# A change to a kernel

A Trainium2 kernel in Tile for eight cores. Each change is traced through the code before it is run; then its result is given, and at the end why.

## The inputs

From the reference program:

~~~python
kernel_name = 'mk_seq_postln_d1_jaxref_r8_c03fac'
~~~

The reference program's inputs, by name, type and shape, before any split over the cores:

~~~text
L0_attn_x: bfloat16 [1, 2048, 128]
L0_attn_Wq: bfloat16 [128, 128]
L0_attn_Wk: bfloat16 [128, 128]
L0_attn_Wv: bfloat16 [128, 256]
L0_attn_Wg: bfloat16 [128, 256]
L0_attn_Wgk1: bfloat16 [128, 16]
L0_attn_Wgk2: bfloat16 [16, 128]
L0_attn_bgk2: bfloat16 [128]
L0_attn_Wo: bfloat16 [256, 128]
L0_attn_g_norm_weight: bfloat16 [64]
L0_ffn_Wr: bfloat16 [128, 8]
L0_ffn_br: bfloat16 [8]
L0_ffn_W1: bfloat16 [8, 128, 512]
L0_ffn_b1: bfloat16 [8, 512]
L0_ffn_W2: bfloat16 [8, 512, 128]
L0_ffn_b2: bfloat16 [8, 128]
~~~

## The kernel

This version passes the check below.

~~~python
from contextlib import ExitStack
import concourse.bass as bass
from concourse import mybir
from concourse.masks import make_identity
ACT = mybir.ActivationFunctionType
OP = mybir.AluOpType
BF = mybir.dt.bfloat16
F32 = mybir.dt.float32
U16 = mybir.dt.uint16
ET = mybir.EngineType
def input_shard_spec():
    return {"L0_attn_x": (None, ("core_a", "core_b", "hbm"), None)}
def kernel(tc, ins, outs):
    nc = tc.nc
    PE, DV, SC, GP, SY = nc.tensor, nc.vector, nc.scalar, nc.gpsimd, nc.sync
    x, out = ins["L0_attn_x"], outs[0]
    def sync_dep(frm, to, why):
        tc.add_manual_dep(frm.ins, to.ins.name, mybir.DependencyInfo(mybir.DependencyClass.Sync, mybir.DependencyReason.DATA), reason=why)
    with tc.sbuf_pool(name="sb", bufs=1) as sb, tc.sbuf_pool(name="wk", bufs=4) as wk, tc.psum_pool(name="psd", bufs=1) as psd, tc.psum_pool(name="ps", bufs=7) as psp:
        def T(shape, dt, name):
            return sb.tile(shape, dt, name=name)
        def PS(shape, dt=F32, name="p"):
            return psp.tile(shape, dt, name=name, tag="ps")
        SC.preload_act_table_set("natural_log_exp_and_others")
        xn = T([128, 2, 128], BF, "xn")
        SY.dma_start(out=xn[:], in_=x[0].rearrange("(p t) d -> p t d", t=2))
        wg1 = T([128, 16], BF, "wg1")
        SC.dma_start(out=wg1[:], in_=ins["L0_attn_Wgk1"][:, :])
        wg2 = T([17, 128], BF, "wg2")
        SY.dma_start(out=wg2[0:16, :], in_=ins["L0_attn_Wgk2"][:, :])
        SC.dma_start(out=wg2[16:17, :], in_=ins["L0_attn_bgk2"][:].unsqueeze(0))
        wkv = T([128, 384], BF, "wkv")
        SY.dma_start(out=wkv[:, 0:128], in_=ins["L0_attn_Wk"][:, :])
        SY.dma_start(out=wkv[:, 128:384], in_=ins["L0_attn_Wv"][:, :])
        wq = T([128, 128], BF, "wq")
        SY.dma_start(out=wq[:], in_=ins["L0_attn_Wq"][:, :])
        wg = T([128, 256], BF, "wg")
        SY.dma_start(out=wg[:], in_=ins["L0_attn_Wg"][:, :])
        wo = T([128, 2, 128], BF, "wo")
        SY.dma_start(out=wo[:], in_=ins["L0_attn_Wo"].rearrange("(j p) d -> p j d", p=128))
        w1 = T([128, 8, 512], BF, "w1")
        w2 = T([128, 8, 4, 128], BF, "w2")
        w1d = ins["L0_ffn_W1"].rearrange("e d h -> d e h")
        w2d = ins["L0_ffn_W2"].rearrange("e (p c) d -> p e c d", c=4)
        SY.dma_start(out=w1[:, 0:4], in_=w1d[:, 0:4])
        gw = T([128, 1], BF, "gw")
        for j in range(2):
            SY.dma_start(out=gw[64 * j:64 * j + 64, :], in_=ins["L0_attn_g_norm_weight"][:].unsqueeze(1))
        wr = T([128, 8], BF, "wr")
        SY.dma_start(out=wr[:], in_=ins["L0_ffn_Wr"][:, :])
        br = T([128, 8], BF, "br")
        SY.dma_start(out=br[:], in_=ins["L0_ffn_br"][:].unsqueeze(0).broadcast_to([128, 8]))
        b1 = T([128, 8, 4], BF, "b1")
        SY.dma_start(out=b1[:], in_=ins["L0_ffn_b1"].rearrange("e (p c) -> p e c", c=4))
        b2 = T([8, 128], BF, "b2")
        SY.dma_start(out=b2[:], in_=ins["L0_ffn_b2"][:, :])
        late = [SY.dma_start(out=w2[:, 0:4], in_=w2d[:, 0:4]),
                SY.dma_start(out=w2[:, 4:8], in_=w2d[:, 4:8]),
                SY.dma_start(out=w1[:, 4:8], in_=w1d[:, 4:8])]
        idb = T([128, 128], BF, "idb")
        U = T([128, 128], BF, "U")
        Cx = T([128, 144], BF, "Cx")
        woT = T([128, 2, 128], BF, "woT")
        xtp = T([128, 2, 128], BF, "xtp")
        nlst, lst = T([128, 128], BF, "nlst"), T([128, 128], BF, "lst")
        nones, ones = T([128, 128], BF, "nones"), T([128, 128], BF, "ones")
        r1 = T([17, 256], BF, "r1")
        hm = T([128, 4, 64], BF, "hm")
        cm = T([128, 8, 4, 16], BF, "cm")
        at = [T([128, 8, 4, 16], BF, f"at{t}") for t in range(2)]
        one1 = T([1, 128], F32, "one1")
        big = T([1, 16], F32, "big")
        lt8, st8 = T([8, 8], F32, "lt8"), T([8, 8], F32, "st8")
        bo = T([128, 128], BF, "bo")
        io8 = T([128, 8], F32, "io8")
        wos = T([128, 2, 144], BF, "wos")
        MA = T([128, 512], BF, "MA")
        MB = T([128, 4, 128], BF, "MB")
        MAk = MA[:, 0:256].rearrange("p (i j) -> p i j", i=4)
        zd = T([128, 512], BF, "zd")
        pdum = psd.tile([128, 512], F32, name="pdum")
        msgt = T([1, 128], F32, "msgt")
        msg = T([128, 64], BF, "msg")
        evt = T([8, 128], F32, "evt")
        every = T([128, 8, 64], BF, "every")
        def tril(m, op, val, pat, base=0, mul=1):
            GP.memset(m[:], val)
            GP.affine_select(out=m[:], in_=m[:], pattern=pat, compare_op=op, fill=0.0, base=base, channel_multiplier=mul)
        def warm(*ns):
            for n in ns:
                PE.matmul(pdum[:, 0:n], lhsT=zd[:, 0:128], rhs=zd[:, 0:n], start=True, stop=True)
        def exp16(o, i):
            SC.activation(o, i, ACT.Exp, scale=-1.0 / 16)
        def mb_cols(i):
            n = 16 * (i + 5)
            DV.tensor_tensor(MB[:, i, 0:n], U[:, 16 * i + 71:16 * i + 72].broadcast_to([128, n]), U[:, 0:n], OP.subtract)
        with tc.manual_schedule(engines={ET.PE, ET.Activation, ET.DVE, ET.Pool}):
            make_identity(nc, idb[:])
            tril(U, OP.is_ge, 1.0, [[1, 128]], mul=-1)
            GP.memset(r1[:], 1.0)
            exchange = ExitStack()
            cc = exchange.enter_context(tc.collective(replica_groups=[list(range(8))], shared_outs=[evt[:], every[:]], sems=2))
            tril(nlst, OP.is_gt, -1.0, [[-1, 128]])
            GP.memset(nones[:], -1.0)
            GP.memset(big[:, 0:8], 0.0)
            GP.memset(big[:, 8:16], 1.0e6)
            tril(lt8, OP.is_gt, 1.0, [[-1, 8]])
            tril(st8, OP.is_gt, 1.0, [[1, 8]], mul=-1)
            tril(lst, OP.is_gt, 1.0, [[-1, 128]])
            GP.memset(ones[:], 1.0)
            GP.memset(one1[:], 1.0)
            GP.memset(hm[:], 0.0)
            for h in range(4):
                GP.memset(hm[32 * h:32 * h + 32, h, :], 1.0)
            tril(cm, OP.is_ge, 1.0, [[16, 8], [0, 4], [1, 16]], mul=-1)
            GP.memset(bo[:], 0.0)
            GP.memset(bo[0:64, 0:64], 1.0 / 64)
            GP.memset(bo[64:128, 64:128], 1.0 / 64)
            GP.tensor_scalar(Cx[:, 0:128], idb[:], -1.0 / 128, None, OP.add)
            GP.iota(io8[:], pattern=[[1, 8]], base=0, channel_multiplier=0, allow_small_or_imprecise_dtypes=True)
            pid = SC.partition_id()
            tri = T([8, 8], F32, "tri")
            bigr = T([1, 8], F32, "bigr")
            DV.memset(zd[:], 0.0)
            DV.memset(MA[:, 0:256], 0.0)
            DV.memset(MB[:], 0.0)
            for t in range(2):
                DV.memset(at[t][:], 0.0)
            for i in range(3):
                mb_cols(i)
            warm(512, 512, 512, 256)
            px = [PS([128, 128], BF, name=f"px{t}") for t in range(2)]
            for t in range(2):
                PE.transpose(px[t][:], xn[:, t, :], idb[:])
            warm(128, 128, 128, 64)
            xt = T([128, 128, 2], BF, "xt")
            xtf = xt[:].rearrange("d p t -> d (p t)")
            DV.tensor_copy(xt[:, :, 0], px[0][:])
            SC.copy(xt[:, :, 1], px[1][:])
            pr = [PS([16, 128], name=f"pr{b}") for b in range(2)]
            for b in range(2):
                PE.matmul(pr[b][:], lhsT=wg1[:], rhs=xtf[:, 128 * b:128 * b + 128], start=True, stop=True)
            warm(128, 128, 128, 64)
            mb_cols(3)
            DV.tensor_copy(MA[:, 384:512], U[:])
            DV.tensor_copy(r1[0:16, 0:128], pr[0][:])
            SC.copy(r1[0:16, 128:256], pr[1][:])
            pz = PS([128, 2, 128], name="pz")
            for b in range(2):
                PE.matmul(pz[:, b, :], lhsT=r1[:, 128 * b:128 * b + 128], rhs=wg2[:], start=True, stop=True)
            for i in range(4):
                n = 16 * (i + 1)
                DV.tensor_tensor(MAk[:, i, 0:n], U[:, 16 * i + 7:16 * i + 8].broadcast_to([128, n]), U[:, 0:n], OP.subtract)
            DV.tensor_tensor(MA[:, 256:384].rearrange("p (i j) -> p i j", i=8), U[:].rearrange("p (i j) -> p i j", i=8),
                             U[:, 7::16].unsqueeze(2).broadcast_to([128, 8, 16]), OP.subtract)
            za = T([128, 2, 128], F32, "za")
            zab = T([128, 2, 128], BF, "zab")
            zm = T([128, 2, 128], BF, "zm")
            SC.activation(tri[:], lt8[:], ACT.Copy, scale=st8[:, bass.ds(pid, 1)])
            SC.copy(bigr[:], big[:, bass.ds(8 - pid, 8)])
            SC.activation(za[:], pz[:], ACT.Abs)
            SC.activation(za[:], za[:], ACT.Exp, scale=-1.0)
            SC.activation(zab[:], za[:], ACT.Ln, bias=1.0)
            DV.tensor_scalar(zm[:], pz[:], -160.0, 0.0, OP.max, OP.min)
            pkv = [PS([128, 384], name=f"pkv{b}") for b in range(2)]
            kv = T([128, 2, 384], BF, "kv")
            for b in range(2):
                PE.matmul(pkv[b][:], lhsT=xtf[:, 128 * b:128 * b + 128], rhs=wkv[:], start=True, stop=True)
            DV.tensor_copy(kv[:, 0, :], pkv[0][:])
            prv = PS([128, 2, 128], name="prv")
            prv2 = PS([128, 128], name="prv2")
            def sums(src, l, o, last):
                kw = dict(start=False, stop=last, skip_group_check=True)
                PE.matmul(prv[:, 0, :], lhsT=l[:], rhs=src[:, 0, :], **kw)
                PE.matmul(prv[:, 1, :], lhsT=l[:], rhs=src[:, 1, :], **kw)
                PE.matmul(prv[:, 0, :], lhsT=o[:], rhs=src[:, 1, :], **kw)
            PE.matmul(prv[:].rearrange("p a b -> p (a b)"), lhsT=zd[:, 0:128], rhs=zd[:, 0:256], start=True, stop=True)
            pk = PS([128, 256], name="pk")
            PE.matmul(pk[:], lhsT=wkv[:, 0:128], rhs=xtf, start=True, stop=True)
            sums(zm, nlst, nones, False)
            PE.matmul(prv2[:], lhsT=nlst[:], rhs=zm[:, 0, :], start=True, stop=False)
            pq = PS([128, 256], name="pq")
            PE.matmul(pq[:], lhsT=wq[:], rhs=xtf, start=True, stop=True)
            sums(zab, lst, ones, True)
            PE.matmul(prv2[:], lhsT=lst[:], rhs=zab[:, 0, :], start=False, stop=True)
            sp = T([128, 2, 128], BF, "sp")
            DV.tensor_tensor(sp[:], zab[:], zm[:], OP.subtract)
            SC.copy(kv[:, 1, :], pkv[1][:])
            erv = T([128, 3, 128], BF, "erv")
            exp16(erv[:, 0:2, :], prv[:])
            kr = T([128, 3, 128], BF, "kr")
            kt = T([128, 256], BF, "kt")
            qs = T([128, 256], BF, "qs")
            SCL = 32.0 ** -0.5
            DV.tensor_copy(kt[:, 0:128], pk[:, 0:128])
            DV.tensor_scalar(qs[:, 0:128], pq[:, 0:128], SCL, None, OP.mult)
            def mm_M(t, part):
                p = PS([128, 512], name=f"pM{t}{part}")
                PE.matmul(p[:], lhsT=sp[:, t, :], rhs=(MB[:].rearrange("p a b -> p (a b)") if part else MA[:]), start=True, stop=True)
                return p
            pM00 = mm_M(0, 0)
            ptot = PS([1, 128], name="ptot")
            for b in range(2):
                PE.matmul(ptot[:], lhsT=ones[:, 0:1], rhs=sp[:, b, :], start=(b == 0), stop=(b == 1))
            DV.tensor_tensor(kr[:, 0:2, :], erv[:, 0:2, :], kv[:, :, 0:128], OP.mult)
            DV.tensor_copy(msgt[:], ptot[:])
            DV.tensor_copy(kt[:, 128:256], pk[:, 128:256])
            pM01 = mm_M(0, 1)
            pS = PS([128, 64], name="pS")
            for b in range(2):
                for h in range(4):
                    PE.matmul(pS[32 * h:32 * h + 32, :], lhsT=kr[:, b, 32 * h:32 * h + 32], rhs=kv[:, b, 128 + 64 * h:192 + 64 * h],
                              start=(b == 0), stop=(b == 1), tile_position=(0, 32 * h))
            DV.tensor_copy(msg[:], pS[:])
            DV.tensor_scalar(qs[:, 128:256], pq[:, 128:256], SCL, None, OP.mult)
            s0, s1 = cc.sems
            inc0 = cc.remote_dma_broadcast_einops(evt[:], msgt[:], remote_sem=s0, repeat="R p f -> S (R p) f")
            inc1 = cc.remote_dma_broadcast_einops(every[:], msg[:], remote_sem=s1, repeat="R p f -> S p R f")
            cc.wait_inc(s0, inc0, acquire=[evt[:]])
            cc.wait_inc(s1, inc1, acquire=[every[:]])
            exchange.close()
            eA = [T([128, 512], BF, f"eA{t}") for t in range(2)]
            eB = [T([128, 4, 128], BF, f"eB{t}") for t in range(2)]
            qh = [T([128, 8, 16], BF, f"qh{t}") for t in range(2)]
            qbd = [T([128, 8, 4, 16], BF, f"qbd{t}") for t in range(2)]
            khe = [T([128, 4, 64], BF, f"khe{t}") for t in range(2)]
            kho = [T([128, 4, 128], BF, f"kho{t}") for t in range(2)]
            stb = T([128, 4, 64], BF, "stb")
            qi = T([128, 128], BF, "qi")
            qc = T([128, 256], BF, "qc")
            po = [PS([128, 2, 128], name=f"po{t}") for t in range(2)]
            def ex(t, p0, p1):
                exp16(eA[t][:], p0[:])
                exp16(eB[t][:].rearrange("p a b -> p (a b)"), p1[:])
            def q_hat(t):
                DV.tensor_tensor(qh[t][:].rearrange("p a b -> p (a b)"), qs[:, 128 * t:128 * t + 128], eA[t][:, 256:384], OP.mult)
            def q_bd(t, eng):
                eng.tensor_tensor(qbd[t][:], qh[t][:].unsqueeze(2).broadcast_to([128, 8, 4, 16]), hm[:, :, 0:16].unsqueeze(1).broadcast_to([128, 8, 4, 16]), OP.mult)
            def k_hat(t):
                DV.tensor_tensor(khe[t][:], eA[t][:, 0:256].rearrange("p (i j) -> p i j", i=4), kt[:, 128 * t:128 * t + 64].unsqueeze(1).broadcast_to([128, 4, 64]), OP.mult)
                DV.tensor_tensor(kho[t][:], eB[t][:], kt[:, 128 * t:128 * t + 128].unsqueeze(1).broadcast_to([128, 4, 128]), OP.mult)
            def scores(t):
                p = PS([128, 8, 4, 16], name=f"pat{t}")
                PE.matmul(p[64:128, 0:4].rearrange("p a b c -> p (a b c)"), lhsT=zd[:, 0:64], rhs=zd[:, 0:256], start=True, stop=True)
                for i in range(4):
                    PE.matmul(p[0:64, i], lhsT=khe[t][:, i, :], rhs=qbd[t][:, i], start=True, stop=True)
                for i in range(4):
                    PE.matmul(p[:, 4 + i], lhsT=kho[t][:, i, :], rhs=qbd[t][:, 4 + i], start=True, stop=True)
                return p
            def select(t, pat):
                DV.copy_predicated(at[t][:], cm[:].bitcast(U16), pat[:])
            def half(t, b):
                return po[t][:].rearrange("p j (i B I b) -> p j i B I b", i=4, B=2, b=2)[:, :, :, b]
            def perm(ap):
                return ap.rearrange("p (a i b t) -> p t i a b", i=4, b=2, t=2)
            def intra(b):
                for t in range(2):
                    for h in range(4):
                        h0 = 64 * (h % 2)
                        PE.matmul(half(t, b)[h0:h0 + 64, h // 2], lhsT=kv[:, b, 128 + 64 * h:192 + 64 * h],
                                  rhs=at[b][:, :, h, :].rearrange("p I (i b t) -> p t i I b", i=4, b=2)[:, t], start=False, stop=False, skip_group_check=True)
            ex(0, pM00, pM01)
            exp16(erv[:, 2, :], prv2[:])
            pM10 = mm_M(1, 0)
            pM11 = mm_M(1, 1)
            ex(1, pM10, pM11)
            pg = PS([128, 2, 2, 128], name="pg")
            for j in range(2):
                for t in range(2):
                    PE.matmul(pg[:, t, j, :], lhsT=wg[:, 128 * j:128 * j + 128], rhs=perm(xtf)[:, t], start=True, stop=True)
            pg = pg[:].rearrange("p t j n -> p t (j n)")
            for t in range(2):
                PE.matmul(po[t][:].rearrange("p a b -> p (a b)"), lhsT=zd[:, 0:128], rhs=zd[:, 0:256], start=True, stop=True)
            q_hat(0)
            k_hat(0)
            q_bd(0, DV)
            GP.tensor_tensor(kr[:, 2, :], erv[:, 2, :], kv[:, 0, 0:128], OP.mult)
            warm(256, 256)
            q_hat(1)
            q_bd(1, DV)
            k_hat(1)
            pw = PS([128, 8], name="pw")
            PE.matmul(pw[:], lhsT=one1[:], rhs=bigr[:], start=True, stop=False)
            PE.matmul(pw[:], lhsT=evt[:], rhs=tri[:], start=False, stop=True)
            GP.tensor_tensor(qi[:], qs[:, 128:256], eA[1][:, 384:512], OP.mult)
            GP.tensor_tensor(qc[:, 0:128], qs[:, 0:128], eA[0][:, 384:512], OP.mult)
            pats0 = scores(0)
            pwo = PS([128, 264], name="pwo")
            for j in range(2):
                PE.matmul(pwo[:, 128 * j:128 * j + 128], lhsT=wo[:, j, :], rhs=idb[:], start=True, stop=True)
            PE.matmul(pwo[:, 256:264], lhsT=Cx[:, 0:128], rhs=wr[:], start=True, stop=True)
            pP = PS([128, 64], name="pP")
            for h in range(4):
                PE.matmul(pP[32 * h:32 * h + 32, :], lhsT=kr[:, 2, 32 * h:32 * h + 32], rhs=kv[:, 0, 128 + 64 * h:192 + 64 * h],
                          start=True, stop=True, tile_position=(0, 32 * h))
            pats1 = scores(1)
            got = PE.matmul(pdum[0:64, 0:64], lhsT=every[:, 7, :], rhs=every[:, 0, :], start=True, stop=True)
            ws = T([128, 8], F32, "ws")
            NDG = 6
            dg = T([128, NDG, 128], BF, "dg")
            wev = T([128, 8 - NDG, 64], BF, "wev")
            sP = T([128, 64], BF, "sP")
            sg = T([128, 2, 256], F32, "sg")
            sgb = T([128, 2, 256], BF, "sgb")
            gt = T([128, 2, 256], BF, "gt")
            SC.activation(sg[:], pg, ACT.Relu, bias=40.0)
            exp16(ws[:], pw[:])
            SC.activation(sg[:], sg[:], ACT.Exp, scale=-1.0, bias=40.0)
            SC.copy(sP[:], pP[:])
            for s in range(NDG, 8):
                SC.activation(wev[:, s - NDG, :], every[:, s, :], ACT.Copy, scale=ws[:, s:s + 1])
            SC.activation(sg[:], sg[:], ACT.Ln, bias=1.0)
            SC.activation(sgb[:], sg[:], ACT.Exp, scale=-1.0)
            GP.affine_select(out=dg[:], in_=ws[:, 0:NDG].unsqueeze(2).broadcast_to([128, NDG, 128]), pattern=[[0, NDG], [-1, 128]], compare_op=OP.is_equal, fill=0.0, base=0, channel_multiplier=1)
            GP.tensor_tensor(stb[:], sP[:].unsqueeze(1).broadcast_to([128, 4, 64]), hm[:], OP.mult)
            GP.tensor_tensor(qc[:, 128:256], qi[:], eA[0][:, 511:512].broadcast_to([128, 128]), OP.mult)
            select(0, pats0)
            warm(256)
            psi = PS([128, 64], name="psi")
            for s in range(8):
                if s < NDG:
                    PE.matmul(psi[:], lhsT=dg[:, s, :], rhs=every[:, s, :], start=(s == 0), stop=False)
                else:
                    PE.matmul(psi[:], lhsT=idb[:], rhs=wev[:, s - NDG, :], start=False, stop=(s == 7))
            intra(0)
            sin = T([128, 4, 64], BF, "sin")
            select(1, pats1)
            DV.tensor_tensor(sin[:], psi[:].unsqueeze(1).broadcast_to([128, 4, 64]), hm[:], OP.mult)
            for t in range(2):
                for j in range(2):
                    PE.matmul(half(t, 1)[:, j], lhsT=stb[:, 2 * j:2 * j + 2, :].rearrange("p a b -> p (a b)"), rhs=perm(qi[:])[:, t], start=False, stop=False, skip_group_check=True)
            intra(1)
            DV.tensor_copy(woT[:].rearrange("p j k -> p (j k)"), pwo[:, 0:256])
            DV.tensor_copy(Cx[:, 128:136], pwo[:, 256:264])
            DV.tensor_tensor(Cx[:, 136:144], pwo[:, 256:264], Cx[:, 128:136], OP.subtract)
            for t in range(2):
                for j in range(2):
                    PE.matmul(po[t][:, j, :], lhsT=sin[:, 2 * j:2 * j + 2, :].rearrange("p a b -> p (a b)"), rhs=perm(qc[:])[:, t], start=False, stop=True, skip_group_check=True)
            pwc = PS([128, 2, 136], name="pwc")
            for j in range(2):
                PE.matmul(pwc[:, j, :], lhsT=woT[:, j, :], rhs=Cx[:, 0:136], start=True, stop=True)
                PE.matmul(pwc[:, j, 128:136], lhsT=woT[:, j, :], rhs=Cx[:, 136:144], start=False, stop=True, skip_group_check=True)
            DV.tensor_tensor(gt[:], sgb[:], pg, OP.mult)
            DV.tensor_scalar(wos[:, :, 0:136], pwc[:], gw[:], None, OP.mult)
            GP.tensor_copy(xtp[:].rearrange("d t (i a b) -> d t i a b", i=4, b=2), xt[:].rearrange("d (a i b) t -> d t i a b", i=4, b=2))
            for d in late:
                sync_dep(d, got, "weights behind the state exchange")
            WIDE = ((0, 1), (1, 1), (3, 1), (4, 1), (5, 1), (7, 1))
            nb1 = T([128, 8, 4], F32, "nb1")
            b1z = T([128, 2 * len(WIDE), 8], BF, "b1z")
            GP.tensor_scalar(nb1[:], b1[:], -1.0, None, OP.mult)
            GP.memset(b1z[:], 0.0)
            for k, (e, c2) in enumerate(WIDE):
                GP.tensor_copy(b1z[:, 2 * k:2 * k + 2, e], b1[:, e, 2 * c2:2 * c2 + 2])
            gtt = gt[:].rearrange("p t (j n) -> p t j n", j=2)
            sq = [T([128, 2, 128], BF, f"sq{t}") for t in range(2)]
            og = [T([128, 2, 128], BF, f"og{t}") for t in range(2)]
            of = [T([128, 2, 128], BF, f"of{t}") for t in range(2)]
            rs = [T([128, 2, 128], BF, f"rs{t}") for t in range(2)]
            pms = [PS([128, 256], name=f"pms{t}") for t in range(2)]
            pa = [PS([128, 144], name=f"pa{t}") for t in range(2)]
            px1 = [PS([128, 128], BF, name=f"px1{t}") for t in range(2)]
            x1 = T([128, 2, 128], F32, "x1")
            x1n = T([128, 2, 128], BF, "x1n")
            x1b = T([128, 2, 128], BF, "x1b")
            sqj = T([128, 2, 128], BF, "sqj")
            ss = T([128, 2], F32, "ss")
            rr = T([128, 2], F32, "rr")
            scr = T([128, 2, 8], F32, "scr")
            mx = T([128, 2, 8], F32, "mx")
            ix = T([128, 2, 8], mybir.dt.uint32, "ix")
            ww = T([128, 2], F32, "ww")
            ed = T([128, 2], F32, "ed")
            we = T([128, 2, 8], F32, "we")
            wt2 = T([128, 2, 8], F32, "wt2")
            web = T([128, 2, 8], BF, "web")
            wtb = T([8, 2, 128], BF, "wtb")
            acc = T([128, 2, 128], F32, "acc")
            bb = T([128, 2, 128], F32, "bb")
            cen = T([128, 2, 128], F32, "cen")
            b2c = T([8, 128], BF, "b2c")
            fin = T([128, 256], BF, "fin")
            st62 = T([128, 2, 6], F32, "st62")
            mv2 = T([128, 2, 2], F32, "mv2")
            rr2 = T([128, 2], F32, "rr2")
            hb, py, ph, ty = [None] * 8, [None] * 8, {}, {}
            psc = pdum[:, 0:16].rearrange("p (t e) -> p t e", t=2)
            pwt = pdum[0:8, 0:256].rearrange("p (t n) -> p t n", t=2)
            pbc = pdum[0:8, 256:384]
            pbb = pdum[:, 256:512].rearrange("p (t d) -> p t d", t=2)
            def w1p(e, c2):
                if hb[e] is None:
                    hb[e] = wk.tile([128, 4, 256], BF, name="hb")
                p = ph[e, c2] = PS([128, 2, 256], name="ph")
                for k2 in range(2):
                    PE.matmul(p[:, k2, :], lhsT=w1[:, e, 2 * c2 + k2::4], rhs=x1bf, start=True, stop=True)
            def ev_act(e, c2, ks=(0, 1)):
                for k2 in ks:
                    c = 2 * c2 + k2
                    SC.activation(hb[e][:, c, :], ph[e, c2][:, k2, :], ACT.Relu, bias=b1[:, e, c:c + 1])
            def ev_dve(e, c2):
                assert (e, c2) in WIDE
                c = slice(2 * c2, 2 * c2 + 2)
                DV.tensor_tensor(hb[e][:, c, :], ph[e, c2][:], nb1[:, e, c].unsqueeze(2).broadcast_to([128, 2, 256]), OP.max)
            def ffn2(e):
                if e < 4:
                    if e % 2 == 0:
                        py[e] = PS([128, 2, 2, 128], name="py")
                        py[e], py[e + 1] = py[e][:, 0], py[e][:, 1]
                else:
                    py[e] = PS([128, 2, 128], name="py")[:]
                for t in range(2):
                    for c in range(4):
                        PE.matmul(py[e][:, t, :], lhsT=hb[e][:, c, 128 * t:128 * t + 128], rhs=w2[:, e, c, :], start=(c == 0), stop=(c == 3))
            def scale(e):
                y = ty[e] = wk.tile([128, 2, 128], F32, name="ty")
                DV.tensor_tensor(y[:], py[e], we[:, :, e:e + 1].broadcast_to([128, 2, 128]), OP.mult)
            def comb(e, first=None):
                if e not in ty:
                    scale(e)
                GP.tensor_tensor(acc[:], (first if first is not None else acc)[:], ty[e][:], OP.add)
            def comb_dve(e):
                for t in range(2):
                    DV.scalar_tensor_tensor(acc2[:, t, :], py[e][:, t, :], we[:, t, e:e + 1], acc2[:, t, :], OP.mult, OP.add)
            def score(t, part):
                c = 128 + 8 * part
                DV.scalar_tensor_tensor(scr[:, t, :], pa[t][:, c:c + 8], rr[:, t:t + 1], scr[:, t, :] if part else br[:], OP.mult, OP.add)
            def top2():
                for t in range(2):
                    DV.max(mx[:, t, :], scr[:, t, :])
                DV.tensor_tensor(ed[:], mx[:, :, 1], mx[:, :, 0], OP.subtract)
            def top2_index():
                for t in range(2):
                    DV.max_index(ix[:, t, :], mx[:, t, :], scr[:, t, :])
                for k, w_ in ((0, we), (1, wt2)):
                    DV.tensor_tensor(w_[:], io8[:].unsqueeze(1).broadcast_to([128, 2, 8]), ix[:, :, k:k + 1].broadcast_to([128, 2, 8]), OP.is_equal)
            def weights():
                DV.tensor_scalar(ww[:], ed[:], 1.0, None, OP.add)
                DV.tensor_tensor(wt2[:], wt2[:], ed[:].unsqueeze(2).broadcast_to([128, 2, 8]), OP.mult)
                DV.reciprocal(ww[:], ww[:])
                DV.tensor_tensor(we[:], we[:], wt2[:], OP.add)
                DV.tensor_tensor(we[:], we[:], ww[:].unsqueeze(2).broadcast_to([128, 2, 8]), OP.mult)
                GP.tensor_copy(web[:], we[:])
            def bias_const():
                PE.matmul(pbc, lhsT=idb[0:8, 0:8], rhs=b2[:], start=True, stop=False)
                for k in range(len(WIDE)):
                    e, c2 = WIDE[k]
                    for k2 in range(2):
                        PE.matmul(pbc, lhsT=b1z[:, 2 * k + k2, :], rhs=w2[:, e, 2 * c2 + k2, :], start=False, stop=(k == len(WIDE) - 1 and k2 == 1))
            def bias2():
                for t in range(2):
                    PE.matmul(pwt[:, t, :], lhsT=web[:, t, :], rhs=idb[:], start=True, stop=True)
                SC.copy(wtb[:], pwt)
            def bias2_mm():
                for t in range(2):
                    PE.matmul(pbb[:, t, :], lhsT=wtb[:, t, :], rhs=b2c[:], start=True, stop=True)
            def bias2_add():
                DV.tensor_tensor(bb[:], x1[:], pbb, OP.add)
            SC.activation(sq[0][:], po[0][:], ACT.Square)
            SC.activation(sq[1][:], po[1][:], ACT.Square)
            DV.tensor_tensor(og[0][:], gtt[:, 0], po[0][:], OP.mult)
            DV.tensor_tensor(og[1][:], gtt[:, 1], po[1][:], OP.mult)
            for t in range(2):
                PE.matmul(pms[t][:], lhsT=bo[:], rhs=sq[t][:].rearrange("p a b -> p (a b)"), start=True, stop=True)
            for t in range(2):
                PE.matmul(pa[t][:], lhsT=xtp[:, t, :], rhs=Cx[:], start=True, stop=False)
            warm(512, 512)
            DV.scalar_tensor_tensor(wos[:, :, 136:144], pwc[:, :, 128:136], gw[:], wos[:, :, 128:136], OP.mult, OP.subtract)
            for t in range(2):
                SC.activation(pms[t][:], pms[t][:], ACT.Ln, bias=1e-5)
            for t in range(2):
                SC.activation(rs[t][:].rearrange("p a b -> p (a b)"), pms[t][:], ACT.Exp, scale=-0.5)
                DV.tensor_tensor(of[t][:], og[t][:], rs[t][:], OP.mult)
                for j in range(2):
                    PE.matmul(pa[t][:], lhsT=of[t][:, j, :], rhs=wos[:, j, :], start=False, stop=(j == 1))
                if t == 0:
                    warm(256)
            warm(512)
            bias_const()
            for t in range(2):
                SC.activation(sqj[:, t, :], pa[t][:, 0:128], ACT.Square, accum_out=ss[:, t:t + 1])
            SC.activation(rr[:], ss[:], ACT.Ln, scale=1.0 / 128, bias=1e-5)
            SC.activation(rr[:], rr[:], ACT.Exp, scale=-0.5)
            DV.tensor_scalar(x1n[:, 0, :], pa[0][:, 0:128], rr[:, 0:1], None, OP.mult)
            SC.activation(x1n[:, 1, :], pa[1][:, 0:128], ACT.Copy, scale=rr[:, 1:2])
            for t in range(2):
                PE.transpose(px1[t][:], x1n[:, t, :], idb[:])
            score(0, 0)
            score(1, 0)
            score(0, 1)
            DV.tensor_copy(x1b[:, 0, :], px1[0][:])
            SC.copy(b2c[:], pbc)
            SC.copy(x1b[:, 1, :], px1[1][:])
            x1bf = x1b[:].rearrange("p a b -> p (a b)")
            score(1, 1)
            top2()
            for t in range(2):
                SC.activation(x1[:, t, :], pa[t][:, 0:128], ACT.Copy, scale=rr[:, t:t + 1])
            w1p(0, 0)
            ev_act(0, 0)
            w1p(0, 1)
            ev_dve(0, 1)
            SC.activation(ed[:], ed[:], ACT.Exp)
            w1p(1, 0)
            ev_act(1, 0)
            w1p(1, 1)
            top2_index()
            ev_dve(1, 1)
            w1p(2, 0)
            ev_act(2, 0)
            weights()
            w1p(2, 1)
            ev_act(2, 1)
            ffn2(0)
            w1p(3, 1)
            ev_dve(3, 1)
            w1p(3, 0)
            ev_act(3, 0)
            ffn2(1)
            w1p(4, 1)
            ev_dve(4, 1)
            bias2()
            w1p(4, 0)
            ev_act(4, 0)
            scale(0)
            scale(1)
            GP.tensor_tensor(acc[:], ty[0][:], ty[1][:], OP.add)
            ffn2(2)
            w1p(5, 0)
            ev_act(5, 0)
            bias2_mm()
            bias2_add()
            GP.tensor_tensor(acc[:], acc[:], bb[:], OP.add)
            ffn2(3)
            comb(2)
            comb(3)
            w1p(5, 1)
            ev_dve(5, 1)
            w1p(6, 0)
            ev_act(6, 0)
            ffn2(4)
            scale(4)
            acc2 = ty[4]
            w1p(7, 1)
            ev_dve(7, 1)
            w1p(6, 1)
            ev_act(6, 1)
            ffn2(5)
            w1p(7, 0)
            ev_act(7, 0)
            comb_dve(5)
            for t in range(2):
                DV.tensor_tensor(acc[:, t, :], acc2[:, t, :], acc[:, t, :], OP.add)
            acc2 = acc
            ffn2(6)
            comb_dve(6)
            py7 = [PS([128, 128], name=f"py7{t}") for t in range(2)]
            for t in range(2):
                for c in (2, 3, 0, 1):
                    PE.matmul(py7[t][:], lhsT=hb[7][:, c, 128 * t:128 * t + 128], rhs=w2[:, 7, c, :], start=(c == 2), stop=(c == 1))
                DV.scalar_tensor_tensor(acc[:, t, :], py7[t][:], we[:, t, 7:8], acc[:, t, :], OP.mult, OP.add)
            for t in range(2):
                DV.bn_stats(st62[:, t, :], acc[:, t, :])
            for t in range(2):
                DV.bn_aggr(mv2[:, t, :], st62[:, t, :])
            SC.activation(rr2[:], mv2[:, :, 1], ACT.Ln, bias=1e-5)
            SC.activation(rr2[:], rr2[:], ACT.Exp, scale=-0.5)
            for t in range(2):
                DV.tensor_scalar(cen[:, t, :], acc[:, t, :], mv2[:, t, 0:1], None, OP.subtract)
            DV.tensor_scalar(fin[:, 0:128], cen[:, 0, :], rr2[:, 0:1], None, OP.mult)
            SC.activation(fin[:, 128:256], cen[:, 1, :], ACT.Copy, scale=rr2[:, 1:2])
        ev = [T([128, 512], BF, f"ev{i}") for i in range(4)]
        od = out[0].rearrange("(q i b) d -> i q (b d)", i=4, b=4)
        with tc.collective(replica_groups=[list(range(8))], shared_outs=[e[:] for e in ev], sems=4) as cc:
            for i in range(4):
                inc = cc.remote_dma_broadcast_einops(ev[i][:], fin[32 * i:32 * i + 32, :], remote_sem=cc.sems[i], repeat="R (a b) f -> S (R a) (b f)", sizes={"b": 2})
                cc.wait_inc(cc.sems[i], inc, acquire=[ev[i][:]])
        for i in range(4):
            SY.dma_start(out=od[i], in_=ev[i][:])
~~~

## The check

Each version is built for the chip and then run in the instruction-level simulator with its race detector on. The run must end, and the outputs must be finite and agree with the reference within bounds. A version can fail by a data race, a semaphore race, a deadlock, NaN or inf, wrong values, a read of memory that it has not written, or a refusal by the build. The simulator fills memory that was never written with NaN and refuses most reads of bytes that still belong to an earlier tile. Tile gives a tile its slot at its first write; tiles of one tag take their slots in the order in which the code first writes them, while other ready work may be reordered; a deadlock over slots is found when the kernel is built. The race detector takes semaphore waits and drains, with what follows from them, as order. Queue order serves between TensorE's matmuls and transposes, except in the row-tile case below; on another engine it does not order a compute instruction's write after an earlier compute instruction's read, whatever the distance. It also counts as data races, when nothing orders them, two engines on one PSUM bank and 32-partition quadrant, reads included; two matmuls from different row tiles of one tiling mode into one bank and quadrant; and two Pool instructions in which different Q7 cores both read or both write the same 16 partitions, the cores being counted from each operand's start partition. A wait on an engine's compute instruction covers its earlier compute instructions. Most reads of SBUF or PSUM bytes last written under another tensor's name are refused, padding included.

## Change 1, to the kernel above

~~~diff
--- before.py
+++ after.py
@@ -279,9 +279,9 @@
             q_hat(1)
             q_bd(1, DV)
             k_hat(1)
-            pw = PS([128, 8], name="pw")
-            PE.matmul(pw[:], lhsT=one1[:], rhs=bigr[:], start=True, stop=False)
-            PE.matmul(pw[:], lhsT=evt[:], rhs=tri[:], start=False, stop=True)
+            pw = PS([128, 16], name="pw")
+            PE.matmul(pw[:, 0:8], lhsT=one1[:], rhs=bigr[:], start=True, stop=False)
+            PE.matmul(pw[:, 0:8], lhsT=evt[:], rhs=tri[:], start=False, stop=True)
             GP.tensor_tensor(qi[:], qs[:, 128:256], eA[1][:, 384:512], OP.mult)
             GP.tensor_tensor(qc[:, 0:128], qs[:, 0:128], eA[0][:, 384:512], OP.mult)
             pats0 = scores(0)
@@ -304,7 +304,7 @@
             sgb = T([128, 2, 256], BF, "sgb")
             gt = T([128, 2, 256], BF, "gt")
             SC.activation(sg[:], pg, ACT.Relu, bias=40.0)
-            exp16(ws[:], pw[:])
+            exp16(ws[:], pw[:, 0:8])
             SC.activation(sg[:], sg[:], ACT.Exp, scale=-1.0, bias=40.0)
             SC.copy(sP[:], pP[:])
             for s in range(NDG, 8):
@@ -332,22 +332,24 @@
             intra(1)
             DV.tensor_copy(woT[:].rearrange("p j k -> p (j k)"), pwo[:, 0:256])
             DV.tensor_copy(Cx[:, 128:136], pwo[:, 256:264])
+            DV.tensor_tensor(gt[:, 0], sgb[:, 0], pg[:, 0], OP.mult)
             DV.tensor_tensor(Cx[:, 136:144], pwo[:, 256:264], Cx[:, 128:136], OP.subtract)
             for t in range(2):
                 for j in range(2):
                     PE.matmul(po[t][:, j, :], lhsT=sin[:, 2 * j:2 * j + 2, :].rearrange("p a b -> p (a b)"), rhs=perm(qc[:])[:, t], start=False, stop=True, skip_group_check=True)
-            pwc = PS([128, 2, 136], name="pwc")
+            wom = T([128, 2], F32, "wom")
             for j in range(2):
-                PE.matmul(pwc[:, j, :], lhsT=woT[:, j, :], rhs=Cx[:, 0:136], start=True, stop=True)
-                PE.matmul(pwc[:, j, 128:136], lhsT=woT[:, j, :], rhs=Cx[:, 136:144], start=False, stop=True, skip_group_check=True)
-            DV.tensor_tensor(gt[:], sgb[:], pg, OP.mult)
-            DV.tensor_scalar(wos[:, :, 0:136], pwc[:], gw[:], None, OP.mult)
+                PE.matmul(pw[:, 8 + j:9 + j], lhsT=woT[:, j, :], rhs=ones[:, 0:1], start=True, stop=True)
+            DV.tensor_scalar(wom[:], pw[:, 8:10], 1.0 / 128, None, OP.mult)
+            DV.tensor_tensor(gt[:, 1], sgb[:, 1], pg[:, 1], OP.mult)
             GP.tensor_copy(xtp[:].rearrange("d t (i a b) -> d t i a b", i=4, b=2), xt[:].rearrange("d (a i b) t -> d t i a b", i=4, b=2))
             for d in late:
                 sync_dep(d, got, "weights behind the state exchange")
             WIDE = ((0, 1), (1, 1), (3, 1), (4, 1), (5, 1), (7, 1))
             nb1 = T([128, 8, 4], F32, "nb1")
             b1z = T([128, 2 * len(WIDE), 8], BF, "b1z")
+            gwf = T([128, 1], F32, "gwf")
+            GP.tensor_copy(gwf[:], gw[:])
             GP.tensor_scalar(nb1[:], b1[:], -1.0, None, OP.mult)
             GP.memset(b1z[:], 0.0)
             for k, (e, c2) in enumerate(WIDE):
@@ -357,6 +359,7 @@
             og = [T([128, 2, 128], BF, f"og{t}") for t in range(2)]
             of = [T([128, 2, 128], BF, f"of{t}") for t in range(2)]
             rs = [T([128, 2, 128], BF, f"rs{t}") for t in range(2)]
+            pwc = PS([128, 2, 8], name="pwc")
             pms = [PS([128, 256], name=f"pms{t}") for t in range(2)]
             pa = [PS([128, 144], name=f"pa{t}") for t in range(2)]
             px1 = [PS([128, 128], BF, name=f"px1{t}") for t in range(2)]
@@ -459,13 +462,20 @@
             SC.activation(sq[0][:], po[0][:], ACT.Square)
             SC.activation(sq[1][:], po[1][:], ACT.Square)
             DV.tensor_tensor(og[0][:], gtt[:, 0], po[0][:], OP.mult)
+            for j in range(2):
+                DV.tensor_scalar(wos[:, j, 0:128], wo[:, j, :], wom[:, j:j + 1], gwf[:], OP.subtract, OP.mult)
+            DV.tensor_scalar(wos[:, :, 128:136], pwc[:], gw[:], None, OP.mult)
             DV.tensor_tensor(og[1][:], gtt[:, 1], po[1][:], OP.mult)
             for t in range(2):
                 PE.matmul(pms[t][:], lhsT=bo[:], rhs=sq[t][:].rearrange("p a b -> p (a b)"), start=True, stop=True)
+                if t == 0:
+                    for j in range(2):
+                        for part in range(2):
+                            PE.matmul(pwc[:, j, :], lhsT=woT[:, j, :], rhs=Cx[:, 128 + 8 * part:136 + 8 * part], start=(part == 0), stop=(part == 1))
             for t in range(2):
                 PE.matmul(pa[t][:], lhsT=xtp[:, t, :], rhs=Cx[:], start=True, stop=False)
             warm(512, 512)
-            DV.scalar_tensor_tensor(wos[:, :, 136:144], pwc[:, :, 128:136], gw[:], wos[:, :, 128:136], OP.mult, OP.subtract)
+            DV.scalar_tensor_tensor(wos[:, :, 136:144], pwc[:], gw[:], wos[:, :, 128:136], OP.mult, OP.subtract)
             for t in range(2):
                 SC.activation(pms[t][:], pms[t][:], ACT.Ln, bias=1e-5)
             for t in range(2):
~~~

### Trace

1. The diff, hunk by hunk.
 - Hunk 1: `pw` grows from [128, 8] to [128, 16]; its two matmuls now name columns 0:8. Same tag "ps", one bank.
 - Hunk 2: `exp16(ws[:], pw[:, 0:8])` follows the new shape.
 - Hunk 3: `gt` is made in two halves. The old `pwc` [128, 2, 136], its four matmuls and the `wos[:, :, 0:136]` product leave. New are `wom` [128, 2] F32, two one-column matmuls into `pw[:, 8:10]`, and `gwf`, written on Pool from `gw`.
 - Hunk 4: `pwc = PS([128, 2, 8], name="pwc")`, declared just before `pms`.
 - Hunk 5: DVE gets two products into `wos[:, j, 0:128]` and one into `wos[:, :, 128:136]`. Inside the `pms` loop, at t == 0, four matmuls write `pwc`. The later product into `wos[:, :, 136:144]` reads all of `pwc`.

2. Does the second use of `pw` damage `ws`? Columns 0:8 are complete after the `evt`/`tri` matmul, and `exp16(ws[:], pw[:, 0:8])` reads them on ScalarE. The later matmuls `pw[:, 8 + j:9 + j]` have start=True. The Trainium skill, on PSUM, says that such a start clears written-bits over the whole bank on the written quadrants, not data. The group in 0:8 has ended by then, so no later accumulation needs those bits. For j=0 column 8 is written; for j=1 the bits are cleared again and column 9 is written, while column 8 keeps its data. The ScalarE read and the PE write fall in one bank, but both name the tile `pw`, and Tile serializes two engines on one bank within a tensor. The read of 8:10 by `wom` follows both matmuls in code order.

3. Is `wom` the right mean? `pwo` is filled with lhsT=`wo[:, j, :]` and rhs `idb`, so `woT[d, j, p]` is `wo[p, j, d]`. With lhsT=`woT[:, j, :]` and a column of `ones`, row p gets the sum over d of `wo[p, j, d]`. The multiply by 1/128 gives the row mean. The old form used `Cx[:, 0:128]` = identity − 1/128, which also takes the row mean out. The new product is (`wo` − `wom`)·`gwf`, the same matrix apart from rounding.

4. Are the operands legal? The product has two pointer scalars, `wom[:, j:j + 1]` and `gwf[:]`, both F32, and the VectorE page asks that two such scalars share a dtype. `gwf` is written by `GP.tensor_copy(gwf[:], gw[:])`, SBUF to SBUF, earlier in the code. `wo` comes from its DMA. `ones` comes from a Pool memset. Each of these has its writer before its reader.

5. Does the longer life of `pw` use up the seven "ps" slots? At `pats1` the earlier tiles are `pg`, `po0`, `po1`, `pw`, `pats0`, `pwo` and `pP`: seven. `pP` is freed by `SC.copy(sP[:], pP[:])`, which needs nothing from `pats1`. `psi` then needs a slot, and `select(0, pats0)` frees `pats0` without needing `psi`. For `pms0` there are `pats1` (freed by `select(1, pats1)`), `psi` (by `sin`), and `pwo` and `pw` (by `Cx` and `wom`), all earlier on DVE. From there `po0`, `po1`, `pms0`, `pwc`, `pms1`, `pa0` and `pa1` make seven; `px1` waits for `po`, freed by the squares and `og`. Growth of `pw` stays within its one-bank slot. No cycle appears among these waits.

6. The two halves of `gt`: `gt[:, 0]` reads `sgb[:, 0]` and `pg[:, 0]`, while `gt[:, 1]` takes index 1. `pg` was rearranged to "p t (j n)", so each is [128, 256]. Both halves are written before `gtt` is read by `og`. Coverage is complete.

7. Who writes `pwc` before its first reader? The code order in hunk 5, with each line's engine, is as follows.
 - ScalarE: `sq[0]`, `sq[1]`.
 - DVE: `og[0]`.
 - DVE: `wos[:, 0, 0:128]`, `wos[:, 1, 0:128]`.
 - DVE: `DV.tensor_scalar(wos[:, :, 128:136], pwc[:], gw[:], None, OP.mult)`.
 - DVE: `og[1]`.
 - PE, t=0: `pms[0]`, then `pwc` for j=0 part=0, j=0 part=1, j=1 part=0, j=1 part=1.
 - PE, t=1: `pms[1]`.

 The read of `pwc[:]` stands before all four matmuls. Is there any other writer? The old matmuls into the former `pwc` were removed in hunk 3, and the new name is declared in hunk 4 with no write. So at the DVE line the tile has no writer.

8. Could scheduling turn the pair round? The block is `tc.manual_schedule(engines={ET.PE, ET.Activation, ET.DVE, ET.Pool})`, and dependencies follow the order in which the code states the accesses. A read followed by a write gives an order of the write after the read, never the read after the write. No `sync_dep` names this pair either; the only ones concern `late`. So the dependency runs the wrong way: the matmuls are held behind the read, and the read is held behind nothing that fills `pwc`.

9. What does the read meet? The tile takes its slot at its first write, which is the j=0 part=0 matmul, later than the read. At the read the bank therefore carries no data of this `pwc`: it is either untouched as far as this tile goes or last written under another name such as `pats1`, `psi` or `pwo`. The check refuses a read of that kind, whichever bank it is. A builder that stops at a tile read without a writer would report the same fault earlier; the printed lines do not show which stage speaks.

10. Would the values survive if it were tolerated? `wos[:, :, 128:136]` would hold stale numbers, and `wos[:, :, 136:144]` is computed as `pwc`·`gw` minus them. The sum of the two parts in `score` would then be nearly right only for finite leftovers, with extra rounding. That is beside the point, because the read itself comes first.

11. Remaining places: `pms[0]` and `pwc` lie in separate tiles, hence separate banks. The `pwc` groups for j=0 and j=1 run one after the other, each complete before the next start, so the bit clearing loses nothing. The last product into 136:144 does follow the matmuls.

12. Weighing: steps 2 to 6 and 11 leave no fault. Step 7 leaves one that every schedule meets: DVE reads `pwc` before any instruction writes it. The forecast is a refused read of memory that this tile never wrote, with a builder refusal or a stall over the missing slot as the less likely form of the same fault.

Verdict before the run: it reads memory that it has not written, or goes out of bounds (chance of passing: 3 in 100).

### Result

The version read memory that it had not written, or went out of bounds.

~~~text
concourse.bass_interp.WorkerFailure: Worker process crashed during simulation: 1 (exit code 1), 2 (exit code 1), 3 (exit code 1), 4 (exit code 1), 5 (exit code 1), 6 (exit code 1), 7 (exit code 1), 8 (exit code 1)
Worker 1 raised RuntimeError: Attempt to read data for psum tensor pwc_483 (id: 28) accessed memory that's potentially conflicting with
- psi_417 (line 23, id: 27)
(The other workers' errors are in this exception's `raised`, and on stderr.)
~~~

## Trying a fix

Step 7 found this fault: worker 1's refused read of `pwc_483` (id 28), with `psi_417` (id 27) as the conflicting tensor, fits the early product into `wos[:, :, 128:136]`. That product has to follow all four `pwc` matmuls and precede the product into `wos[:, :, 136:144]`.

~~~diff
--- before.py
+++ after.py
@@ -465,5 +465,4 @@
             for j in range(2):
                 DV.tensor_scalar(wos[:, j, 0:128], wo[:, j, :], wom[:, j:j + 1], gwf[:], OP.subtract, OP.mult)
-            DV.tensor_scalar(wos[:, :, 128:136], pwc[:], gw[:], None, OP.mult)
             DV.tensor_tensor(og[1][:], gtt[:, 1], po[1][:], OP.mult)
             for t in range(2):
@@ -476,4 +475,5 @@
                 PE.matmul(pa[t][:], lhsT=xtp[:, t, :], rhs=Cx[:], start=True, stop=False)
             warm(512, 512)
+            DV.tensor_scalar(wos[:, :, 128:136], pwc[:], gw[:], None, OP.mult)
             DV.scalar_tensor_tensor(wos[:, :, 136:144], pwc[:], gw[:], wos[:, :, 128:136], OP.mult, OP.subtract)
             for t in range(2):
~~~

Both `pwc` readers now follow its four matmuls, and both stand before the `pa` matmuls that read `wos`. Slots remain the main risk: `pms0`, `pwc`, `pms1`, `pa0` and `pa1` need five, which `pats1`, `psi`, `pwo`, `pw` and `pg` release through DVE lines that need none of the five. The moved product adds no wait to `og[1]`. A fault in the new `wom` path could still have been hidden, but its arithmetic checks out. Chance of passing: 90 in 100.

The patched version passed the check.

The run confirms that the build, the slots and the values hold with both `pwc` readers after its four matmuls; the patched version was not run on a chip. The patch cures the fault and keeps the rest of the change. It gives up the product's place ahead of `og[1]` in DVE's order. The four `pwc` matmuls could instead move ahead of that product.

## Why change 1 failed

The deciding rule, that most reads of bytes last written under another name are refused, comes from the check. Before the change, the old `pwc` matmuls stood ahead of the product into `wos[:, :, 0:136]`, so the order that Tile takes from the code protected the read.

On a chip. The stale bank would really be read. Because `wos[:, :, 136:144]` later subtracts `wos[:, :, 128:136]`, finite leftovers cancel up to BF16 rounding, so harm to the output is unsettled (not run).

The trace in hindsight. The verdict before the run was right, and by the true cause. Steps 7 and 8 decided it, and both hold. Step 9 left open what the bank would hold and which stage would speak; the message settles `psi` and the simulator. That refusal also settles the alternatives in step 12: the failing version got through the build. The pass of the patched version agrees with steps 2 to 6 and 11, which found no other fault. Step 10's estimate of tolerated values remains not run.

To carry over. When a change moves a tile's writes to a later place, check that each read of the tile, above all one inserted in the same edit, stands in code order after the writes that fill the bytes it reads, since Tile will not turn a read-then-write round.
